# A change to a kernel

A Trainium2 kernel in raw Bass. Each change is traced through the code before it is run; then its result is given, and at the end why.

## The inputs

The reference program's inputs, by name, type and shape:

~~~text
x: float32 [128, 32, 256]
ctx_1024: float32 [128, 257, 256]
L0_xattn_Wq: float32 [256, 256]
L0_xattn_bq: float32 [256]
L0_xattn_Wk: float32 [256, 256]
L0_xattn_bk: float32 [256]
L0_xattn_Wv: float32 [256, 256]
L0_xattn_bv: float32 [256]
L0_xattn_Wo: float32 [256, 256]
L0_xattn_bo: float32 [256]
L0_attn_w_Q: float32 [256, 256]
L0_attn_w_K: float32 [256, 256]
L0_attn_w_V: float32 [256, 256]
L0_ffn_router_w: float32 [8, 256]
L0_ffn_w_gate: float32 [8, 512, 256]
L0_ffn_w_up: float32 [8, 512, 256]
L0_ffn_w_down: float32 [8, 256, 512]
L1_xattn_Wq: float32 [256, 256]
L1_xattn_Wo: float32 [256, 256]
L1_attn_W_qkv: float32 [256, 3072]
L1_attn_W_out: float32 [1024, 256]
L1_ffn_weight: float32 [256, 256]
~~~

## The kernel

This version passes the check below. Parts that the changes do not touch are left out, as marked.

~~~python
from contextlib import ExitStack
import numpy as np
import concourse.bass as bass
from concourse import mybir
F32 = mybir.dt.float32
F32R = mybir.dt.float32r
BF16 = mybir.dt.bfloat16
U32 = mybir.dt.uint32
I32 = mybir.dt.int32
ALU = mybir.AluOpType
ACT = mybir.ActivationFunctionType
AX_X = mybir.AxisListType.X
P = 128
B, T, D = 128, 32, 256
S = 257
S_EVEN = S + 1
KD = D // P
H = 16
BPG = P // T
G = B * T // P
GPS = 4
SB = -(-S // 32)
SP = SB * 32
SG = G // GPS
# ... lines 25 to 28 left out
E, HID = 8, 512
KH = HID // P
W_GATE = KD * HID
W_EXPERT = 2 * W_GATE + KH * D
N_SPLIT = E * 2 * KD
N_TILES = 2 * B * T // P + E - 1
E_FIRST, E_SECOND = 3, 5
CHUNK, ROUTE_STEPS = 16, 13
READY = B - 25
# ... lines 38 to 43 stand in the diff
          "minus_half": GPS, "count": P, "from_end": 1}
ROUND = 1.5 * 2.0 ** 23
STAGES = ("x0", "s0", "moe", "x1", "s1")
CROSS = ("x0", "x1")
POOL_SPLIT = (("s1", "qkv0"), ("s1", "qkv2"), ("s1", "out"))
SELF = ("s0", "s1")
# ... lines 50 to 55 left out
    def at(self, *event):
        assert self.events[self.raised] == event, (self.name, self.events[self.raised], event)
        self.raised += 1
        return self.sem, self.by
class Engine:
    def __init__(self, do):
        self.do, self.seen = do, {}
    def wait_ge(self, count, *event):
        value = count.value[event]
        if self.seen.get(count.name, 0) < value:
            self.do.wait_ge(count.sem, value)
            self.seen[count.name] = value
# ... lines 68 to 73 left out
        before, self.emptied[slot] = self.emptied[slot], (count, *event)
# ... lines 75 to 82 left out
        self.var, self.rstd, self.xn = (count(f"{name}_{n}", grid(tags, range(SG))) for n in ("var", "rstd", "xn"))
        self.mean, self.shift = (count(f"{name}_{n}", grid(on_act, range(SG))) for n in ("mean", "shift"))
        self.T = count(f"{name}_T", grid(tags, range(SG), range(KD)))
class Signals:
    def __init__(self, nc, stack):
        def count(name, events, by=1):
            return Count(nc, stack, name, events, by)
# ... lines 90 to 121 left out
        self.inv, self.weighed, self.weighed_T, self.attn = (count(n, cross(p)) for n in ("inv", "weighed", "weighed_T", "attn"))
# ... lines 123 to 128 left out
        self.s_v = count("s_v", grid(("s1",), g, half))
        self.s_score, self.s_max, self.s_shift, self.s_exp, self.s_probT, self.s_inv, self.s_pv, self.s_out = (
            count("s_" + n, grid(SELF, g)) for n in ("score", "max", "shift", "exp", "probT", "inv", "pv", "out"))
# ... lines 132 to 153 left out
        self.r_qkv_ps = count("r_qkv_ps", [event for n in range(1 - GPS, G + V_LAG) for event in [
            *[("qk", m) for m in range((n + GPS - 1) * GPS, (n + GPS) * GPS) if m in blocks], *[("v", n - V_LAG, c) for c in half if n >= V_LAG]]])
        self.r_w, self.r_rot = count("r_w", grid(blocks)), count("r_rot", grid(blocks))
        self.r_moved = [count(f"r_moved{i}", grid(blocks[i::W_TILES], range(2)), 16) for i in range(W_TILES)]
        self.s_masked = count("s_masked", grid(g))
        self.a_hi, self.a_lo = (count("a_" + n, grid(g, (1, 0))) for n in ("hi", "lo"))
        self.a_o_ps, self.s_x1 = count("a_o_ps", grid(g)), count("s_x1", grid(g))
# ... lines 161 to 171 stand in the diff
        out = [(*head, x) for head in out for x in r]
    return out
def pieces_of(tag, name):
    return 2 if tag == "s1" else 1
def slot(b):
    return b % BPS // 8 * 8 + b % 2 * 4 + b % 8 // 2
def split_product(pe, out, lhs, rhs, pieces):
    steps = []
# ... lines 180 to 182 left out
    for n, (a, b) in enumerate(steps):
        last = pe.do.matmul(out, a, b, start=n == 0, stop=n == len(steps) - 1)
# ... lines 185 to 190 left out
class Weight(Split):
# ... lines 192 to 197 left out
        self.columns = int(np.prod(shape[1:])) // len(stages)
    def load(self, sp):
        for i, stage in enumerate(self.stages):
            sp.do.dma_start(stage[:, 0:self.columns], self.dram[:, i * self.columns:(i + 1) * self.columns]).then_inc(
                *self.s.w_in[self.tag, self.name].at(i))
    def split_hi(self, act, *some):
        for i, stage in enumerate(self.stages):
# ... lines 205 to 208 left out
            act.do.activation(self.hi[:, c], stage[:, 0:self.columns], ACT.Copy).then_inc(*self.s.w_hi.at(self.tag, self.name, i))
    def split_lo(self, engine, *some):
        for i, stage in enumerate(self.stages):
# ... lines 212 to 216 left out
            engine.do.tensor_tensor(self.lo[:, c], stage[:, 0:self.columns], self.hi[:, c].bitcast(F32), ALU.subtract).then_inc(
                *self.lo_done.at(self.tag, self.name, i))
    def await_split(self, pe):
        last = len(self.stages) - 1
        pe.wait_ge(self.s.w_hi, self.tag, self.name, last)
        pe.wait_ge(self.lo_done, self.tag, self.name, last)
    def part(self, k, c0, c1):
        return self.pair(lambda t: t[:, k * self.width + c0:k * self.width + c1])
class LayerNorm:
    def __init__(self, nc, stack, s, tag, X, consts, dest, buffers=1, on_act=False, tiles=None, held=1):
        self.s, self.tag, self.X, self.consts, self.dest, self.held = s, tag, X, consts, dest, held
# ... lines 228 to 230 left out
        self.mv = t("mean_var", [P, held * GPS, 2])
        self.var = t("var", [P, held * GPS])
        self.rstd = self.var if held > 1 else t("rstd", [P, GPS])
        self.minus_mean = t("minus_mean", [P, held * GPS]) if on_act else None
        self.shift = (self.minus_mean if held > 1 else t("shift", [P, GPS])) if on_act else None
        self.xn = [t(f"xn{i}", [P, GPS, D]) for i in range(buffers)]
    def rows(self, i):
        return self.xn[i % len(self.xn)][:, :, :]
    def own(self, i):
        return slice(i % self.held * GPS, (i % self.held + 1) * GPS)
    def take_stats(self, dve, i, j):
        c, tag, own = self.c, self.tag, self.own(i)
        dve.do.bn_stats(self.stats[:, j, :], self.X[:, GPS * i + j, :]).then_inc(*c.stats.at(tag, i, j))
        dve.wait_ge(c.stats, tag, i, j)
        dve.do.bn_aggr(self.mv[:, own.start + j, :], self.stats[:, j, :]).then_inc(*c.aggr.at(tag, i, j))
        if j == GPS - 1:
            dve.wait_ge(c.aggr, tag, i, j)
            if self.on_act and i >= self.held:
                dve.wait_ge(c.xn if self.held > 1 else c.shift, tag, i - self.held)
            dve.do.tensor_scalar(self.var[:, own], self.mv[:, own, 1], LN_EPS, None, ALU.add).then_inc(*c.var.at(tag, i))
            if self.on_act:
                dve.do.tensor_scalar(self.minus_mean[:, own], self.mv[:, own, 0], -1.0, None, ALU.mult).then_inc(*c.mean.at(tag, i))
    def root(self, pool, i):
        c, tag, own = self.c, self.tag, self.own(i)
        pool.wait_ge(c.var, tag, i)
        if self.on_act and i >= self.held:
            pool.wait_ge(c.xn, tag, i - self.held)
        pool.do.tensor_tensor(self.rstd[:, own], self.var[:, own], self.consts["minus_half"][:, :], ALU.pow).then_inc(*c.rstd.at(tag, i))
        if self.on_act:
            pool.wait_ge(c.rstd, tag, i)
            pool.wait_ge(c.mean, tag, i)
            pool.do.tensor_tensor(self.shift[:, own], self.minus_mean[:, own], self.rstd[:, own], ALU.mult).then_inc(*c.shift.at(tag, i))
    def scale(self, dve, i):
        c, tag, first = self.c, self.tag, self.own(i).start
        dve.wait_ge(c.rstd, tag, i)
        if i >= len(self.xn):
            dve.wait_ge(c.T, tag, i - len(self.xn), KD - 1)
# ... lines 268 to 271 left out
        ins.then_inc(*c.xn.at(tag, i))
    def scale_on_act(self, act, i, some=range(GPS)):
        c, tag, first = self.c, self.tag, self.own(i).start
        act.wait_ge(c.shift, tag, i)
        if i >= len(self.xn):
            act.wait_ge(c.T, tag, i - len(self.xn), KD - 1)
        for j in some:
            n = first + j
            ins = act.do.activation(self.rows(i)[:, j, :], self.X[:, GPS * i + j, :], ACT.Identity, bias=self.shift[:, n:n + 1],
                                    scale=self.rstd[:, n:n + 1])
        if some[-1] == GPS - 1:
            ins.then_inc(*c.xn.at(tag, i))
    def turn_to(self, pe, i, k, bank, emptied):
        pe.wait_ge(self.c.xn, self.tag, i)
# ... lines 286 to 290 left out
    def turn(self, pe, i, k, ring):
        bank, emptied = ring.take(("xT", i, k), self.s.xT_lo, self.tag, i, k)
        self.turn_to(pe, i, k, bank, emptied)
    def at(self, t, i, k):
        return t[:, k, :] if t.shape[2] == GPS * P else t[:, k, i * GPS * P:(i + 1) * GPS * P]
# ... lines 296 to 308 left out
class Gates:
# ... lines 310 to 336 left out
        at = (KD * e + k % KD) * HID
# ... lines 338 to 341 left out
    def fetch(self, sp, w, e):
        sp.wait_ge(self.s.gate_left, N_SPLIT - 1, "lo")
        begin, down, end = e * W_EXPERT, e * W_EXPERT + 2 * W_GATE, (e + 1) * W_EXPERT
# ... lines 345 to 349 left out
class Ready:
    END = 229344
    def __init__(self, nc, s, X, consts, mats):
# ... lines 353 to 358 left out
        def part(at, size, k):
# ... lines 360 to 371 left out
    def turn(self, pe, k, banks):
        bank, emptied = banks.take(("ready", k), self.s.t_xT, 0, k)
        self.ln.turn_to(pe, 0, k, bank, emptied)
    def keep_turned(self, act, k, banks):
        act.wait_ge(self.ln.c.T, "s0", 0, k)
        act.do.activation(self.xT[:, k, :], banks["ready", k][:, :], ACT.Copy).then_inc(*self.s.t_xT.at(0, k))
# ... lines 378 to 386 left out
        for begin, end in ((0, self.EARLY * KD * S), (2 * ctx + y + 6 * wide, 2 * ctx + y + 6 * wide + KD * D)):
# ... lines 388 to 418 left out
class CrossAttention:
    def __init__(self, nc, stack, s, tag, X, ctx, consts, mats, biases, first, share=None, y_out=None, x_left=None, gates=None, opening=None, ready=None):
        self.s, self.tag, self.X, self.ctx, self.consts, self.biases, self.first = s, tag, X, ctx, consts, biases, first
# ... lines 422 to 438 left out
        self.inv = [sb(f"inv{i}", [P, 2, HG]) for i in range(2)]
# ... lines 440 to 457 left out
        self.banks = Ring([stack.enter_context(nc.psum_tensor(f"ps_{i}_{tag}", [P, 512], F32)) for i in range(3)])
# ... lines 459 to 556 left out
    def tensor(self, pe):
        s, tag, w, banks = self.s, self.tag, self.w, self.banks
# ... lines 559 to 576 left out
        def project_v(b, j):
            bank, emptied = banks.take(("v", b, j), s.v, tag, b, j)
            pe.wait_ge(s.ctx_hi, tag, b)
            pe.wait_ge(s.ctx_lo, tag, b)
            pe.wait_ge(s.pad, tag)
            w["v"].await_split(pe)
            if emptied:
                pe.wait_ge(*emptied)
            split_product(pe, bank[:, 0:S_EVEN], lambda k: w["v"].part(k, j * P, (j + 1) * P),
                          lambda k: self.ctxT[b % 3].pair(lambda t: t[:, k, 0:S_EVEN]), KD).then_inc(*s.v_ps.at(b, j))
        def scores(b):
# ... lines 588 to 614 left out
        def project_out(a):
# ... lines 616 to 672 left out
        s, tag, banks = self.s, self.tag, self.banks
# ... lines 674 to 768 left out
    def vector(self, dve):
        s, tag, banks = self.s, self.tag, self.banks
# ... lines 771 to 819 left out
        def add_out(g):
            dve.wait_ge(s.o_ps, tag, g // 2)
            dve.do.tensor_tensor(self.X[:, g, :], self.X[:, g, :], banks["o", g][:, 0:D], ALU.add).then_inc(*s.x_out.at(tag, g))
# ... lines 823 to 923 left out
    def gpsimd(self, pool):
        s, tag = self.s, self.tag
        def ctx_lo(b):
# ... lines 927 to 931 left out
            pool.do.tensor_tensor(self.ctxT[b % 3].lo[:, :, 0:S], self.ctx_in[g % 2][:, j, :, :],
                                  self.ctxT[b % 3].hi[:, :, 0:S].bitcast(F32), ALU.subtract).then_inc(*s.ctx_lo.at(tag, b))
# ... lines 934 to 993 left out
class SelfSoftmax:
# ... lines 995 to 1000 left out
    def scores(self, pe, g, q_k):
        s, R = self.s, self.order.R
        if g:
            pe.wait_ge(s.s_masked, g - 1)
        for heads, q, k in q_k(g):
            for b in range(BPG):
                for r in range(R):
                    ins = pe.do.matmul(self.score[b * T:(b + 1) * T, r, heads, :], q(b, r), k(b, r), start=True, stop=True)
        ins.then_inc(*s.s_score.at("s1", g))
    def mask(self, dve, g):
        s, t, e = self.s, self.t, g % 2
        shifted = t["shifted"][0][:, :]
        dve.wait_ge(s.s_score, "s1", g)
        if g:
            dve.wait_ge(s.s_exp, "s1", g - 1)
        for r in range(self.order.R):
            ins = dve.do.scalar_tensor_tensor(out=self.cell(shifted)[:, r], in0=self.score[:, r], scalar=self.scale,
                                              in1=self.bound.unsqueeze(1).to_broadcast([P, self.order.NH, T]), op0=ALU.mult, op1=ALU.min)
        ins.then_inc(*s.s_masked.at(g))
# ... lines 1020 to 1036 stand in the diff
        dve.wait_ge(s.s_exp, "s1", g)
        dve.do.reciprocal(t["inv"][e][:, :], t["sums"][e][:, :]).then_inc(*s.s_inv.at("s1", g))
        dve.wait_ge(s.s_inv, "s1", g)
        dve.do.tensor_tensor(by_head(t["prob"][0][:, :]), by_head(t["prob"][0][:, :]),
                             t["inv"][e][:, :].unsqueeze(2).to_broadcast([P, H, T]), ALU.mult).then_inc(*s.s_even.at(g))
        dve.wait_ge(s.s_even, g)
        if g >= 2:
            dve.wait_ge(s.s_pv, "s1", g - 2)
        dve.do.transpose(t["probT"][e][:, :], t["prob"][0][:, :]).then_inc(*s.s_probT.at("s1", g))
    def weigh(self, pe, g, out, v, dv):
        s, probT = self.s, self.t["probT"][g % 2]
        pe.wait_ge(s.s_probT, "s1", g)
# ... lines 1049 to 1056 left out
        ins.then_inc(*s.s_pv.at("s1", g))
# ... lines 1058 to 1065 left out
        self.end = nc.sbuf_base + E * W_EXPERT * 4
        self.tile = stack.enter_context(nc.sbuf_tensor("w_moe", [P, E * W_EXPERT], F32))
    def place(self, name, shape):
        at, self.free = self.free, self.free + -(-int(np.prod(shape[1:])) * 4 // 32) * 32
        assert self.free <= self.end
        return self.nc.alloc_sbuf_tensor_at(name, shape, F32, offset=at)
class SelfAttention0:
    def __init__(self, nc, stack, s, X, consts, ready, w):
        self.s, self.X, self.consts = s, X, consts
# ... lines 1075 to 1085 left out
        self.inv = [sb(f"inv{i}", [P, H]) for i in range(2)]
        self.add = [sb(f"add{i}", [P, D]) for i in range(2)]
# ... lines 1088 to 1102 left out
    def turn(self, pe, i, k, banks):
        bank, emptied = banks.take(("xT", i, k), self.s.t_xT, i, k)
        self.ln.turn_to(pe, i, k, bank, emptied)
    def keep_turned(self, act, i, k, banks):
        act.wait_ge(self.ln.c.T, "s0", i, k)
        if i >= 2:
            act.wait_ge(self.s.t_ps["v"], "s0", i - 2, KD - 1)
        act.do.activation(self.xT[i % 2][:, k, :], banks["xT", i, k][:, :], ACT.Copy).then_inc(*self.s.t_xT.at(i, k))
# ... lines 1111 to 1141 left out
    def scores(self, pe, g):
# ... lines 1143 to 1156 left out
    def find_max(self, dve, g):
# ... lines 1158 to 1160 left out
        dve.do.tensor_reduce(self.neg_max[e][:, :, :], src, AX_X, ALU.max, negate=True).then_inc(*s.s_max.at("s0", g))
# ... lines 1162 to 1166 left out
    def exponent(self, act, g):
        s, e = self.s, g % 2
        act.wait_ge(s.s_shift, "s0", g)
        if g >= 2:
            act.wait_ge(s.s_probT, "s0", g - 2)
        act.do.activation(self.prob[e][:, :, :, :], self.shifted[e][:, :, :, :], ACT.Exp).then_inc(*s.s_exp.at("s0", g))
# ... lines 1173 to 1179 left out
    def weigh(self, pe, g):
# ... lines 1181 to 1200 left out
    def add_out(self, pool, g):
        pool.wait_ge(self.s.s_out, "s0", g)
        pool.do.tensor_tensor(self.X[:, g, :], self.X[:, g, :], self.add[g % 2][:, :], ALU.add).then_inc(*self.s.s_x0.at(g))
class Router:
    def __init__(self, nc, stack, s, X, consts, mats, kept, xn_out, x_left):
        self.s, self.X, self.consts, self.mats, self.kept, self.xn_out, self.x_left = s, X, consts, mats, kept, xn_out, x_left
# ... lines 1207 to 1214 left out
        self.top, self.which, self.which_f = sb("top", [P, GPS, 8]), sb("which", [P, GPS, 8], U32), sb("which_f", [P, GPS, 2])
# ... lines 1216 to 1229 left out
    def turn(self, pe, i, k, banks):
        bank, emptied = banks.take(("rows", i, k), self.s.m_xT, i, k)
        self.ln.turn_to(pe, i, k, bank, emptied)
    def keep_turned(self, act, i, k, banks):
        act.wait_ge(self.ln.c.T, "moe", i, k)
        if i >= 2:
            act.wait_ge(self.s.logit_ps, i - 2)
        act.do.activation(self.xT[i % 2][:, k, :], banks["rows", i, k][:, :], ACT.Copy).then_inc(*self.s.m_xT.at(i, k))
# ... lines 1238 to 1250 left out
    def exponent(self, act, i):
        act.wait_ge(self.s.route, i, 2)
        act.do.activation(self.prob[:, :, :], self.logit[:, :, :], ACT.Exp).then_inc(*self.s.route_exp.at(i))
    def shift(self, dve, i, banks):
# ... lines 1255 to 1302 left out
        self.s, self.consts, self.both = s, consts, both
# ... lines 1304 to 1310 left out
    def count(self, pe, i, banks):
        bank, emptied = banks.take(("count", i), self.s.plan, "placed", i)
        pe.wait_ge(self.s.route, i, ROUTE_STEPS - 1)
        if emptied:
            pe.wait_ge(*emptied)
        out = bank[:, 0:(GPS + 1) * E]
        for d in range(GPS + 1):
            ins = pe.do.matmul(out, (self.ones if d else self.below)[:, :],
                               self.both[:, i, GPS - d:2 * GPS + 1 - d, :].rearrange("p g e -> p (g e)"), start=d == 0, stop=d == GPS)
        ins.then_inc(*self.s.counted.at(i))
# ... lines 1321 to 1332 left out
class SelfAndRouter:
# ... lines 1334 to 1337 left out
        self.banks = Ring([stack.enter_context(nc.psum_tensor(f"ps_{i}_s0", [P, 512], F32)) for i in range(2)])
        assert nc.sbuf_base <= ready.limit
    def steps(self):
        for g in range(G + 2 * GPS - 1):
            i, j = g // GPS, g % GPS
            now = g if g < G else None
            after = i + 1 if i + 1 < SG else None
            rows = i - 1 if 0 <= i - 1 < SG else None
            routed = i - 2 if 0 <= i - 2 < SG else None
            yield g, now, j, after, rows, routed
# ... lines 1348 to 1351 left out
        for g, now, j, after, rows, routed in self.steps():
# ... lines 1353 to 1369 left out
        a, router, banks = self.self, self.router, self.banks
# ... lines 1371 to 1373 left out
        for g, now, j, after, rows, routed in self.steps():
# ... lines 1375 to 1398 left out
        a, router, banks = self.self, self.router, self.banks
# ... lines 1400 to 1404 left out
        for g, now, j, after, rows, routed in self.steps():
# ... lines 1406 to 1425 left out
        a, router, banks = self.self, self.router, self.banks
# ... lines 1427 to 1433 left out
        for g, now, j, after, rows, routed in self.steps():
# ... lines 1435 to 1469 left out
        for g, now, j, after, rows, routed in self.steps():
# ... lines 1471 to 1476 left out
class Experts:
    def __init__(self, nc, stack, s, X, consts, gates, routed, places, w, xn_out, y_out, load_next):
        self.nc, self.s, self.consts, self.gates, self.hot, self.places, self.load_next = (
            nc, s, consts, gates, routed.hot, places, load_next)
# ... lines 1481 to 1508 left out
        self.banks = Ring([ps(str(i)) for i in range(4)])
# ... lines 1510 to 1512 left out
    def tensor(self, pe):
        s, banks = self.s, self.banks
# ... lines 1515 to 1578 left out
        for t in range(N_TILES + 1):
            before = base
# ... lines 1581 to 1592 left out
        s, banks = self.s, self.banks
# ... lines 1594 to 1620 left out
    def vector(self, dve):
        s, banks = self.s, self.banks
        def prefix(shift, n, *name):
            now, moved = slice(E, 2 * E), slice(E - shift, 2 * E - shift)
# ... lines 1625 to 1627 left out
        def plan():
# ... lines 1629 to 1646 left out
            dve.do.tensor_reduce(self.slot[:, :], self.at_own[:, :, :, :].rearrange("p n g e -> p (n g) e"), AX_X, ALU.add).then_inc(
                *s.plan.at("slot"))
            dve.wait_ge(s.plan, "slot")
            dve.do.tensor_scalar(self.tile_f[:, :], self.slot[:, :], 1.0 / P, (P / 2 - 0.5) / P, ALU.mult, ALU.subtract).then_inc(
                *s.plan.at("tile_f"))
            dve.wait_ge(s.plan, "tile_f")
            dve.do.tensor_scalar(self.tile[:, :], self.tile_f[:, :], ROUND, ROUND, ALU.add, ALU.subtract).then_inc(*s.plan.at("tile"))
# ... lines 1654 to 1656 left out
        def plan_experts():
            ends = self.ends[1][0:1, E:].unsqueeze(1).to_broadcast([1, N_TILES, E])
            tiles = self.consts["count"][0:1, 0:N_TILES].unsqueeze(2).to_broadcast([1, N_TILES, E])
            dve.do.tensor_tensor(self.passed[:, :, :], tiles, ends, ALU.is_ge).then_inc(*s.plan.at("passed"))
            dve.wait_ge(s.plan, "passed")
            dve.do.tensor_reduce(self.owner[:, :], self.passed[:, :, :], AX_X, ALU.add).then_inc(*s.plan.at("owner"))
# ... lines 1663 to 1680 left out
        def decode():
# ... lines 1682 to 1686 left out
            dve.do.tensor_tensor(self.pair[:, :], self.over[:, :], code[:, 0:N_TILES], ALU.subtract).then_inc(*s.plan.at("pair"))
# ... lines 1688 to 1695 left out
        dve.do.tensor_copy(self.numbers[:, :], self.consts["count"][:, :]).then_inc(*s.plan.at("zero"))
# ... lines 1697 to 1702 left out
        def x_lo(t):
# ... lines 1704 to 1707 left out
            dve.do.tensor_tensor(x.lo[:, :, :], banks["x", t][:, 0:D].rearrange("p (k q) -> p k q", q=P), x.hi[:, :, :].bitcast(F32),
                                 ALU.subtract).then_inc(*s.x_in_lo.at(t))
# ... lines 1710 to 1726 left out
    def gpsimd(self, pool):
        s = self.s
        def fetch(t):
            pool.wait_ge(s.plan, "from_token")
            for i in range(2):
                pool.wait_ge(s.xn_left[i], SG - 2 + i, "xn")
# ... lines 1733 to 1751 left out
class BitLinear:
    def __init__(self, nc, stack, s, X, consts, weight, banks, out):
        self.s, self.X, self.consts, self.weight, self.banks, self.out = s, X, consts, weight, banks, out
# ... lines 1755 to 1760 left out
        self.stats, self.mv = sb("stats", [P, G, 6]), sb("mv", [P, G, 2])
        self.var, self.rstd, self.minus_mean, self.shift, self.top, self.inv, self.back = (
            sb(n, [P, G]) for n in ("var", "rstd", "minus_mean", "shift", "top", "inv", "back"))
        self.xn = [sb(f"xn{i}", [P, GPS, D]) for i in range(2)]
# ... lines 1765 to 1773 stand in the diff
        if emptied:
            pe.wait_ge(*emptied)
        pe.do.matmul(bank[:, 0:1], self.consts["ones"][:, :], self.row[:, :], start=True, stop=True).then_inc(*self.s.bit_sum.at())
    def sum_rows(self, dve):
        dve.wait_ge(self.s.bit_w_in)
        dve.do.tensor_reduce(self.row[:, :], self.w32[:, :], AX_X, ALU.add, apply_absolute_value=True).then_inc(*self.s.bit_w.at(0))
    def quantise_weight(self, dve):
# ... lines 1781 to 1785 left out
        dve.do.reciprocal(self.inv_scale[:, :], self.wscale[:, :]).then_inc(*s.bit_w.at(2))
        dve.wait_ge(s.bit_w, 2)
        dve.do.tensor_scalar(w32[:, :], w32[:, :], self.inv_scale[:, 0:1], ROUND, ALU.mult, ALU.add).then_inc(*s.bit_w.at(3))
        dve.wait_ge(s.bit_w, 3)
        dve.do.tensor_scalar(w32[:, :], w32[:, :], ROUND, 1.0, ALU.subtract, ALU.min).then_inc(*s.bit_w.at(4))
        dve.wait_ge(s.bit_w, 4)
        dve.do.tensor_scalar(self.wq[:, :], w32[:, :], -1.0, None, ALU.max).then_inc(*s.bit_w.at(5))
    def take_stats(self, dve, g):
        s = self.s
        dve.wait_ge(s.s_x1, g)
# ... lines 1796 to 1848 stand in the diff
            ins = pe.do.transpose(bank[:, k * P:(k + 1) * P], self.xn[g // GPS % 2][:, g % GPS, k * P:(k + 1) * P],
                                  self.consts["ident"][:, :])
        ins.then_inc(*self.s.bit_T.at(g))
    def keep_turned(self, act, g):
        act.wait_ge(self.s.bit_T, g)
        if g >= 3:
            act.wait_ge(self.s.bit_y_ps, g - 3)
        act.do.activation(self.zT[g % 3][:, :], self.banks["z", g][:, 0:D], ACT.Copy).then_inc(*self.s.bit_zT.at(g))
    def product(self, pe, g):
        bank, emptied = self.banks.take(("bit_y", g), self.s.bit_x, g)
        pe.wait_ge(self.s.bit_zT, g)
        pe.wait_ge(self.s.bit_w, 5)
        if emptied:
            pe.wait_ge(*emptied)
        for k in range(KD):
            ins = pe.do.matmul(bank[:, 0:D], self.zT[g % 3][:, k * P:(k + 1) * P], self.wq[:, k * D:(k + 1) * D],
                               start=k == 0, stop=k == KD - 1)
# ... lines 1866 to 1872 stand in the diff
    def __init__(self, nc, stack, s, X, consts, mats, out, opening):
        self.s, self.X, self.consts = s, X, consts
        tag = self.tag = "s1"
# ... lines 1876 to 1881 left out
        self.NB = F1 // 512
# ... lines 1883 to 1889 left out
        self.banks = Ring([opening.ps[:, i, :] for i in range(HG)])
        self.out = halves[:, :, 256:512].rearrange("p b (n q) -> p b n q", q=T)
        self.soft = SelfSoftmax(s, order, self.t, halves[:, 0:R, 0:order.NH * T].rearrange("p r (n q) -> p r n q", q=T),
                                D1 ** -0.5, consts["causal"][:, :])
        self.bit = BitLinear(nc, stack, s, X, consts, mats["bit"], self.banks, out)
# ... lines 1895 to 1904 left out
    def cell(self, m):
        n, part, a = m // QK, m % QK // GPS, m % GPS
        return self.cells[:, a * GPS:(a + 1) * GPS, part, :] if n % 2 else self.cells[:, a * GPS + part, :, :]
    def cell_of(self, g, m):
        n, of, part, a = g // GPS, g % GPS, m // GPS, m % GPS
        return self.cells[:, a * GPS + of, part, :] if n % 2 else self.cells[:, a * GPS + part, of, :]
# ... lines 1911 to 1923 stand in the diff
                if m >= W_TILES:
                    sp.wait_ge(s.r_rot, m - W_TILES)
                for x in range(2):
                    sp.do.dma_start(self.moved[e][x::2, :], self.w_tiles[e][1 - x::2, :]).then_inc(*s.r_moved[e].at(m, x))
# ... lines 1928 to 1936 stand in the diff
            n, i, c = m // QK, m % QK // (QK // 2), m % (QK // 2)
            bank, emptied = banks.take(("qk", m), s.r_w, m)
            if m < len(banks.tiles):
# ... lines 1940 to 1946 left out
        def project_v(g, c):
            n, j = g // GPS, g % GPS
            bank, emptied = banks.take(("v", g, c), s.s_v, tag, g, c)
            self.ln.await_turned(pe, n)
            if emptied:
                pe.wait_ge(*emptied)
            self.wqkv[2].await_split(pe)
            split_product(pe, bank[:, :], lambda k: self.xT[n % 2].pair(lambda a: a[:, k, j * P:(j + 1) * P]),
                          lambda k: self.wqkv[2].part(k, c * 512, (c + 1) * 512), KD).then_inc(*s.r_qkv_ps.at("v", g, c))
        def q_k(g):
            at = lambda m: (lambda b, r: self.cell_of(g, m)[r * D1:(r + 1) * D1, b * T:(b + 1) * T])
            return [(n, at(n), at(QK // 2 + n)) for n in range(self.soft.order.NH)]
        def project_out(g):
            bank, emptied = banks.take(("o", g), s.s_x1, g)
            pe.wait_ge(s.a_hi, g, 0)
            pe.wait_ge(s.a_lo, g, 0)
            if emptied:
                pe.wait_ge(*emptied)
# ... lines 1965 to 1971 stand in the diff
                pe.wait_ge(s.r_rot, (g - 1) // GPS * QK + QK - 1)
                if g >= 3:
                    pe.wait_ge(s.a_lo, g - 3, 0)
                self.soft.scores(pe, g - 1, q_k)
# ... lines 1976 to 1997 stand in the diff
            for k in range(KD):
                if i >= 2:
                    act.wait_ge(s.r_qkv_ps, "v", (i - 1) * GPS - 1, self.NB - 1)
                self.ln.keep_hi(act, i, k, banks, self.xT[i % 2])
        def keep_v(g, c):
            act.wait_ge(s.r_qkv_ps, "v", g, c)
            if g >= 2:
                act.wait_ge(s.s_pv, tag, g - 2)
            act.do.activation(self.v[g % 2][:, c * 512:(c + 1) * 512], banks["v", g, c][:, :], ACT.Copy).then_inc(
                *s.s_v.at(tag, g, c))
        def attn_hi(g, c):
            act.wait_ge(s.s_pv, tag, g)
            if g:
                act.wait_ge(s.a_o_ps, g - 1)
# ... lines 2012 to 2020 stand in the diff
                self.soft.exponent(act, g - 1)
            if out:
                attn_hi(g - 2, 1)
                attn_hi(g - 2, 0)
            if now:
                keep_v(g - V_LAG, 0)
# ... lines 2027 to 2036 stand in the diff
            for k in range(KD):
                if i >= 2:
                    dve.wait_ge(s.r_qkv_ps, "v", (i - 1) * GPS - 1, self.NB - 1)
                self.ln.keep_lo(dve, i, k, banks, self.xT[i % 2])
        def rotate(m):
            by_batch = lambda a: a.rearrange("p (n q) -> p n q", q=T)
            n, part, bank = m // QK, m % QK // GPS, banks["qk", m]
            dve.wait_ge(s.r_qkv_ps, "qk", m)
            if n:
                dve.wait_ge(s.s_score, tag, (n - 1) * GPS + part)
            cos = self.consts["cos"].unsqueeze(1).unsqueeze(1).to_broadcast([P, GPS, BPG, T])
            dve.do.tensor_tensor(self.cell(m).rearrange("p g (b q) -> p g b q", q=T),
                                 bank[:, :].rearrange("p (g b q) -> p g b q", g=GPS, q=T), cos, ALU.mult)
            if m >= W_TILES:
# ... lines 2051 to 2056 stand in the diff
                dve.wait_ge(s.a_o_ps, g - 1)
# ... lines 2058 to 2064 stand in the diff
                self.bit.quantise_weight(dve)
            if before:
                self.soft.mask(dve, g - 1)
# ... lines 2068 to 2071 left out
            if out:
                attn_lo(g - 2, 1)
                attn_lo(g - 2, 0)
            if before:
                self.soft.divide(dve, g - 1)
# ... lines 2077 to 2096 stand in the diff
            e, cell = m % W_TILES, self.cell(m)
# ... lines 2098 to 2104 stand in the diff
            for m in self.blocks(g):
# ... lines 2106 to 2113 stand in the diff
            return stack.enter_context(nc.sbuf_tensor(name, shape, F32))
        s = Signals(nc, stack)
        X = sb("X", [P, G, D])
        table = sb("constants", list(a["tables"].shape))
        starts = np.cumsum([0, *TABLES.values()])
        consts = {n: table[:, c:c + w] for (n, w), c in zip(TABLES.items(), starts.tolist())}
# ... lines 2120 to 2122 left out
        pe, dve, act, pool, sp = Engine(nc.tensor), Engine(nc.vector), Engine(nc.scalar), Engine(nc.gpsimd), Engine(nc.sync)
# ... lines 2124 to 2177 left out
    rows = np.arange(P)
# ... lines 2179 to 2192 left out
        "count": np.tile(rows, (P, 1)),
# ... lines 2194 to 2199 left out
def lay_out(i):
    def pieces(m):
        return m.reshape(m.shape[0] // P, P, m.shape[1]).transpose(1, 0, 2)
    def columns(head, d):
        return (head * XD + d).reshape(-1)
# ... lines 2205 to 2239 left out
    rows = r.results[0]["out"].transpose(1, 0, 2).reshape(B, T, D)
    return rows[np.argsort(BATCHES)]
~~~

## The check

Each version is built for the chip and then run in the instruction-level simulator with its race detector on. The run must end, and the outputs must be finite and agree with the reference within bounds. A version can fail by a data race, a semaphore race, a deadlock, NaN or inf, wrong values, a read of memory that it has not written, or a refusal by the build. The simulator fills memory that was never written with NaN and refuses most reads of bytes that still belong to an earlier tile. The race detector takes semaphore waits and drains, with what follows from them, as order. Queue order serves between TensorE's matmuls and transposes, except in the row-tile case below; on another engine it does not order a compute instruction's write after an earlier compute instruction's read, whatever the distance. It also counts as data races, when nothing orders them, two engines on one PSUM bank and 32-partition quadrant, reads included; two matmuls from different row tiles of one tiling mode into one bank and quadrant; and two Pool instructions in which different Q7 cores both read or both write the same 16 partitions, the cores being counted from each operand's start partition. A wait on an engine's compute instruction covers its earlier compute instructions. Most reads of SBUF or PSUM bytes last written under another tensor's name are refused, padding included.

## Change 1, to the kernel above

~~~diff
--- before.py
+++ after.py
@@ -38,6 +38,8 @@
 D1 = 64
 F1 = H * D1
 QK, W_TILES, V_LAG = 2 * F1 // P, 3, 1
+LAST = G - GPS
+BIT_UNITS = [range(g, g + GPS) for g in range(0, LAST, GPS)] + [range(g, g + 1) for g in range(LAST, G)]
 LN_EPS = 1e-5
 NEG_INF = -1e9
 TABLES = {"ident": P, "pair_scale": 2, "causal": T, "cos": T, "sin": T, "ones": P, "below": P,
@@ -161,11 +163,12 @@
         self.bit_w_in, self.bit_w, self.bit_sum = count("bit_w_in", [()], 16), count("bit_w", grid(range(6))), count("bit_sum", [()])
         self.bit_stats, self.bit_aggr, self.bit_T, self.bit_zT, self.bit_y_ps, self.bit_x = (
             count("bit_" + n, grid(g)) for n in ("stats", "aggr", "T", "zT", "y_ps", "x"))
-        self.bit_rstd = count("bit_rstd", grid(s, ("rstd", "shift")))
+        units = range(len(BIT_UNITS))
+        self.bit_rstd = count("bit_rstd", grid(units, ("rstd", "shift")))
         self.bit_var, self.bit_xn, self.bit_top, self.bit_a, self.bit_inv, self.bit_back, self.bit_z0, \
-            self.bit_z1, self.bit_z = (count("bit_" + n, grid(s)) for n in (
+            self.bit_z1, self.bit_z = (count("bit_" + n, grid(units)) for n in (
                 "var", "xn", "top", "a", "inv", "back", "z0", "z1", "z"))
-        self.stored = count("stored", grid(s), 16)
+        self.stored = count("stored", grid(units), 16)
 def grid(*ranges):
     out = [()]
     for r in ranges:
@@ -1020,17 +1023,18 @@
         dve.wait_ge(s.s_masked, g)
         dve.do.tensor_reduce(self.stat(t["neg_max"][e][:, :]), self.cell(shifted), AX_X, ALU.max, negate=True).then_inc(
             *s.s_max.at("s1", g))
-    def exponent(self, act, g):
+    def exponent(self, act, g, heads=range(H)):
         s, t, e = self.s, self.t, g % 2
         act.wait_ge(s.s_max, "s1", g)
         if g:
             act.wait_ge(s.s_probT, "s1", g - 1)
             act.wait_ge(s.s_inv, "s1", g - 1)
-        for n in range(H):
+        for n in heads:
             own = slice(n * T, (n + 1) * T)
             ins = act.do.activation(t["prob"][0][:, own], t["shifted"][0][:, own], ACT.Exp, bias=t["neg_max"][e][:, n:n + 1],
                                     accum_out=t["sums"][e][:, n:n + 1])
-        ins.then_inc(*s.s_exp.at("s1", g))
+        if heads[-1] == H - 1:
+            ins.then_inc(*s.s_exp.at("s1", g))
     def divide(self, dve, g):
         s, t, e = self.s, self.t, g % 2
         by_head = lambda a: a.rearrange("p (h q) -> p h q", q=T)
@@ -1765,9 +1769,16 @@
         self.zT = [sb(f"zT{i}", [P, D], BF16) for i in range(3)]
     def load(self, sp):
         sp.do.dma_start(self.w32[:, :], self.weight.rearrange("p a b -> p (a b)")).then_inc(*self.s.bit_w_in.at())
-    def store(self, sp, i):
-        sp.wait_ge(self.s.bit_x, i * GPS + GPS - 1)
-        sp.do.dma_start(self.out[:, i * GPS:(i + 1) * GPS, :], self.X[:, i * GPS:(i + 1) * GPS, :]).then_inc(*self.s.stored.at(i))
+    def store(self, sp, u):
+        sp.wait_ge(self.s.bit_x, BIT_UNITS[u][-1])
+        sp.do.dma_start(self.out[:, self.columns(u), :], self.X[:, self.columns(u), :]).then_inc(*self.s.stored.at(u))
+    def unit(self, g):
+        return min(g // GPS, LAST // GPS) + max(g - LAST, 0)
+    def columns(self, u):
+        return slice(BIT_UNITS[u][0], BIT_UNITS[u][-1] + 1)
+    def rows(self, u):
+        first, last = BIT_UNITS[u][0], BIT_UNITS[u][-1]
+        return self.xn[first // GPS % 2][:, first % GPS:last % GPS + 1, :]
     def sum_weight(self, pe):
         bank, emptied = self.banks.take("bit_w", self.s.bit_w, 1)
         pe.wait_ge(self.s.bit_w, 0)
@@ -1796,53 +1807,54 @@
         dve.do.bn_stats(self.stats[:, g, :], self.X[:, g, :]).then_inc(*s.bit_stats.at(g))
         dve.wait_ge(s.bit_stats, g)
         dve.do.bn_aggr(self.mv[:, g, :], self.stats[:, g, :]).then_inc(*s.bit_aggr.at(g))
-        if g % GPS == GPS - 1:
-            sg = slice(g - GPS + 1, g + 1)
+        u = self.unit(g)
+        if g == BIT_UNITS[u][-1]:
+            sg = self.columns(u)
             dve.wait_ge(s.bit_aggr, g)
             dve.do.tensor_scalar(self.minus_mean[:, sg], self.mv[:, sg, 0], -1.0, None, ALU.mult)
-            dve.do.tensor_scalar(self.var[:, sg], self.mv[:, sg, 1], LN_EPS, None, ALU.add).then_inc(*s.bit_var.at(g // GPS))
-    def root(self, pool, i):
-        sg = slice(i * GPS, (i + 1) * GPS)
-        pool.wait_ge(self.s.bit_var, i)
-        pool.do.tensor_tensor(self.rstd[:, sg], self.var[:, sg], self.consts["minus_half"][:, :], ALU.pow).then_inc(
-            *self.s.bit_rstd.at(i, "rstd"))
-        pool.wait_ge(self.s.bit_rstd, i, "rstd")
+            dve.do.tensor_scalar(self.var[:, sg], self.mv[:, sg, 1], LN_EPS, None, ALU.add).then_inc(*s.bit_var.at(u))
+    def root(self, pool, u):
+        sg = self.columns(u)
+        pool.wait_ge(self.s.bit_var, u)
+        pool.do.tensor_tensor(self.rstd[:, sg], self.var[:, sg], self.consts["minus_half"][:, 0:len(BIT_UNITS[u])], ALU.pow).then_inc(
+            *self.s.bit_rstd.at(u, "rstd"))
+        pool.wait_ge(self.s.bit_rstd, u, "rstd")
         pool.do.tensor_tensor(self.shift[:, sg], self.minus_mean[:, sg], self.rstd[:, sg], ALU.mult).then_inc(
-            *self.s.bit_rstd.at(i, "shift"))
-    def scale_on_act(self, act, i):
-        s, xn = self.s, self.xn[i % 2]
-        act.wait_ge(s.bit_rstd, i, "shift")
-        if i >= 2:
-            act.wait_ge(s.bit_T, (i - 1) * GPS - 1)
-        for j in range(GPS):
-            g = i * GPS + j
+            *self.s.bit_rstd.at(u, "shift"))
+    def scale_on_act(self, act, u):
+        s, xn = self.s, self.rows(u)
+        act.wait_ge(s.bit_rstd, u, "shift")
+        if BIT_UNITS[u][-1] >= 2 * GPS:
+            act.wait_ge(s.bit_T, BIT_UNITS[u][-1] - 2 * GPS)
+        for j, g in enumerate(BIT_UNITS[u]):
             ins = act.do.activation(xn[:, j, :], self.X[:, g, :], ACT.Identity, bias=self.shift[:, g:g + 1],
                                     scale=self.rstd[:, g:g + 1])
-        ins.then_inc(*s.bit_xn.at(i))
-    def quantise(self, dve, i):
-        s, sg, xn = self.s, slice(i * GPS, (i + 1) * GPS), self.xn[i % 2]
-        dve.wait_ge(s.bit_xn, i)
-        dve.do.tensor_reduce(self.top[:, sg], xn[:, :, :], AX_X, ALU.max, apply_absolute_value=True).then_inc(*s.bit_top.at(i))
-        dve.wait_ge(s.bit_top, i)
-        dve.do.tensor_scalar(self.top[:, sg], self.top[:, sg], 1e-8, None, ALU.add).then_inc(*s.bit_a.at(i))
-        dve.wait_ge(s.bit_a, i)
-        dve.do.reciprocal(self.inv[:, sg], self.top[:, sg]).then_inc(*s.bit_inv.at(i))
+        ins.then_inc(*s.bit_xn.at(u))
+    def find_top(self, dve, u):
+        s, sg = self.s, self.columns(u)
+        dve.wait_ge(s.bit_xn, u)
+        dve.do.tensor_reduce(self.top[:, sg], self.rows(u), AX_X, ALU.max, apply_absolute_value=True).then_inc(*s.bit_top.at(u))
+        dve.wait_ge(s.bit_top, u)
+        dve.do.tensor_scalar(self.top[:, sg], self.top[:, sg], 1e-8, None, ALU.add).then_inc(*s.bit_a.at(u))
+        dve.wait_ge(s.bit_a, u)
+        dve.do.reciprocal(self.inv[:, sg], self.top[:, sg]).then_inc(*s.bit_inv.at(u))
         dve.do.tensor_scalar(self.back[:, sg], self.top[:, sg], self.wscale[:, 0:1], 1.0 / 127.0, ALU.mult, ALU.mult).then_inc(
-            *s.bit_back.at(i))
-        dve.wait_ge(s.bit_inv, i)
-        for j in range(GPS):
-            g = i * GPS + j
+            *s.bit_back.at(u))
+    def multiply(self, dve, u):
+        s, xn = self.s, self.rows(u)
+        dve.wait_ge(s.bit_inv, u)
+        for j, g in enumerate(BIT_UNITS[u]):
             ins = dve.do.tensor_scalar(xn[:, j, :], xn[:, j, :], self.inv[:, g:g + 1], 127.0, ALU.mult, ALU.mult)
-        ins.then_inc(*s.bit_z0.at(i))
-    def round_z(self, dve, i):
-        s, xn = self.s, self.xn[i % 2]
-        dve.wait_ge(s.bit_z0, i)
-        dve.do.tensor_scalar(xn[:, :, :], xn[:, :, :], 127.0, -128.0, ALU.min, ALU.max).then_inc(*s.bit_z1.at(i))
-        dve.wait_ge(s.bit_z1, i)
-        dve.do.tensor_scalar(xn[:, :, :], xn[:, :, :], ROUND, ROUND, ALU.add, ALU.subtract).then_inc(*s.bit_z.at(i))
+        ins.then_inc(*s.bit_z0.at(u))
+    def round_z(self, dve, u):
+        s, xn = self.s, self.rows(u)
+        dve.wait_ge(s.bit_z0, u)
+        dve.do.tensor_scalar(xn, xn, 127.0, -128.0, ALU.min, ALU.max).then_inc(*s.bit_z1.at(u))
+        dve.wait_ge(s.bit_z1, u)
+        dve.do.tensor_scalar(xn, xn, ROUND, ROUND, ALU.add, ALU.subtract).then_inc(*s.bit_z.at(u))
     def turn(self, pe, g):
         bank, emptied = self.banks.take(("z", g), self.s.bit_zT, g)
-        pe.wait_ge(self.s.bit_z, g // GPS)
+        pe.wait_ge(self.s.bit_z, self.unit(g))
         if emptied:
             pe.wait_ge(*emptied)
         for k in range(KD):
@@ -1866,7 +1878,7 @@
         ins.then_inc(*self.s.bit_y_ps.at(g))
     def add(self, dve, g):
         dve.wait_ge(self.s.bit_y_ps, g)
-        dve.wait_ge(self.s.bit_back, g // GPS)
+        dve.wait_ge(self.s.bit_back, self.unit(g))
         dve.do.scalar_tensor_tensor(out=self.X[:, g, :], in0=self.banks["bit_y", g][:, 0:D], scalar=self.back[:, g:g + 1],
                                     in1=self.X[:, g, :], op0=ALU.mult, op1=ALU.add).then_inc(*self.s.bit_x.at(g))
 class SelfAttention1:
@@ -1911,13 +1923,16 @@
     def blocks(self, g):
         return [m for m in range((g + GPS - 1) * GPS, (g + GPS) * GPS) if m < SG * QK]
     def steps(self):
-        for g in range(1 - GPS, G + 2 + 2 * GPS):
+        for g in range(1 - GPS, LAST + 1):
             n, part = divmod(g + GPS - 1, GPS)
-            done, jd = divmod(g - GPS - 2, GPS)
-            yield g, 0 <= g - V_LAG < G, 1 <= g <= G, 2 <= g < G + 2, n + 1, part, done, jd, g - GPS - 5
+            yield g, g - V_LAG >= 0, g >= 1, g >= 2, n + 1, part, g - GPS - 5
+    def end(self):
+        return range(LAST + 1, G + 1)
+    def ends_at(self, g):
+        return [u for u, groups in enumerate(BIT_UNITS) if groups[-1] == g]
     def sync(self, sp):
         s = self.s
-        for g, now, before, out, n, part, done, jd, last in self.steps():
+        for g, now, before, out, n, part, last in self.steps():
             for m in self.blocks(g):
                 e = m % W_TILES
                 sp.wait_ge(s.r_w, m)
@@ -1928,9 +1943,11 @@
             if g == -1:
                 self.wout.load(sp)
                 self.bit.load(sp)
-            if 0 <= last < G and last % GPS == GPS - 1:
-                self.bit.store(sp, last // GPS)
-        sp.wait_ge(s.stored, SG - 1)
+            for u in self.ends_at(last):
+                self.bit.store(sp, u)
+        for u in range(self.bit.unit(LAST - GPS - 1), len(BIT_UNITS)):
+            self.bit.store(sp, u)
+        sp.wait_ge(s.stored, len(BIT_UNITS) - 1)
     def tensor(self, pe):
         s, tag, banks = self.s, self.tag, self.banks
         def project(m):
@@ -1965,7 +1982,12 @@
             self.wout.await_split(pe)
             split_product(pe, bank[:, 0:D], lambda k: self.attnT.pair(lambda a: a[:, k * P:(k + 1) * P]),
                           lambda k: self.wout.part(k, 0, D), F1 // P).then_inc(*s.a_o_ps.at(g))
-        for g, now, before, out, n, part, done, jd, last in self.steps():
+        def weigh(g):
+            pe.wait_ge(s.s_v, tag, g, self.NB - 1)
+            if g + 1 < G:
+                pe.wait_ge(s.s_masked, g + 1)
+            self.soft.weigh(pe, g, self.out, self.v[g % 2], D1)
+        for g, now, before, out, n, part, last in self.steps():
             if g == 2:
                 self.bit.sum_weight(pe)
             if before:
@@ -1976,22 +1998,55 @@
             for m in self.blocks(g):
                 project(m)
             if out:
-                pe.wait_ge(s.s_v, tag, g - 2, self.NB - 1)
-                if before:
-                    pe.wait_ge(s.s_masked, g - 1)
-                self.soft.weigh(pe, g - 2, self.out, self.v[g % 2], D1)
+                weigh(g - 2)
             if now:
                 project_v(g - V_LAG, 0)
                 project_v(g - V_LAG, 1)
             if n < SG and part == 3:
                 for k in range(KD):
                     self.ln.turn(pe, n, k, banks)
-            if 0 <= last < G:
+            if last >= 0:
                 self.bit.turn(pe, last)
             if out:
                 project_out(g - 2)
-            if 0 <= last < G:
+            if last >= 0:
                 self.bit.product(pe, last)
+        bit = self.bit
+        for g in self.end():
+            if g == G:
+                bit.turn(pe, LAST - GPS - 1)
+            pe.wait_ge(s.a_lo, g - 3, 0)
+            self.soft.scores(pe, g - 1, q_k)
+            if g - V_LAG < G:
+                project_v(g - V_LAG, 0)
+            if g == G:
+                bit.product(pe, LAST - GPS - 1)
+            weigh(g - 2)
+            if g - V_LAG < G:
+                project_v(g - V_LAG, 1)
+            if g < G:
+                bit.turn(pe, g - GPS - 5)
+                project_out(g - 2)
+                bit.product(pe, g - GPS - 5)
+        bit.turn(pe, LAST - 4)
+        bit.turn(pe, LAST - 3)
+        project_out(G - 2)
+        bit.product(pe, LAST - 4)
+        bit.product(pe, LAST - 3)
+        weigh(G - 1)
+        bit.turn(pe, LAST - 2)
+        bit.turn(pe, LAST - 1)
+        project_out(G - 1)
+        bit.product(pe, LAST - 2)
+        bit.product(pe, LAST - 1)
+        bit.turn(pe, LAST)
+        bit.turn(pe, LAST + 1)
+        bit.product(pe, LAST)
+        bit.product(pe, LAST + 1)
+        bit.turn(pe, LAST + 2)
+        bit.product(pe, LAST + 2)
+        bit.turn(pe, LAST + 3)
+        bit.product(pe, LAST + 3)
     def scalar(self, act):
         s, tag, banks = self.s, self.tag, self.banks
         def prepare(i):
@@ -2012,9 +2067,9 @@
             act.do.activation(self.attn_part(self.attnT.hi, c), self.out_part(c), ACT.Copy).then_inc(*s.a_hi.at(g, c))
         for w in self.wqkv[1:]:
             w.split_hi(act)
-        for g, now, before, out, n, part, done, jd, last in self.steps():
-            if 0 <= done < SG and jd == 1:
-                self.bit.scale_on_act(act, done)
+        for g, now, before, out, n, part, last in self.steps():
+            for u in self.ends_at(g - 4):
+                self.bit.scale_on_act(act, u)
             if g == 1:
                 self.wout.split_hi(act)
             if before:
@@ -2027,10 +2082,40 @@
                 keep_v(g - V_LAG, 1)
             if n < SG and part == 3:
                 prepare(n)
-            if 0 <= last < G:
+            if last >= 0:
                 self.bit.keep_turned(act, last)
             if 1 < n < SG and part == 2:
                 self.ln.scale_on_act(act, n)
+        bit = self.bit
+        for g in self.end():
+            if g == G:
+                bit.keep_turned(act, LAST - GPS - 1)
+            self.soft.exponent(act, g - 1, range(H // 2))
+            attn_hi(g - 2, 1)
+            attn_hi(g - 2, 0)
+            self.soft.exponent(act, g - 1, range(H // 2, H))
+            if g - V_LAG < G:
+                keep_v(g - V_LAG, 0)
+                keep_v(g - V_LAG, 1)
+            if g < G:
+                bit.keep_turned(act, g - GPS - 5)
+            if g == LAST + 2:
+                bit.scale_on_act(act, bit.unit(LAST - 1))
+            if g == LAST + 3:
+                bit.scale_on_act(act, bit.unit(LAST))
+        bit.keep_turned(act, LAST - 4)
+        bit.keep_turned(act, LAST - 3)
+        bit.scale_on_act(act, bit.unit(LAST + 1))
+        attn_hi(G - 1, 1)
+        attn_hi(G - 1, 0)
+        bit.scale_on_act(act, bit.unit(LAST + 2))
+        bit.keep_turned(act, LAST - 2)
+        bit.keep_turned(act, LAST - 1)
+        bit.keep_turned(act, LAST)
+        bit.keep_turned(act, LAST + 1)
+        bit.scale_on_act(act, bit.unit(LAST + 3))
+        bit.keep_turned(act, LAST + 2)
+        bit.keep_turned(act, LAST + 3)
     def vector(self, dve):
         s, tag, banks = self.s, self.tag, self.banks
         def prepare(i):
@@ -2051,6 +2136,9 @@
                 dve.wait_ge(s.r_moved[m % W_TILES], m - W_TILES, 1)
             sin = self.consts["sin"].unsqueeze(1).to_broadcast([P, GPS * BPG, T])
             dve.do.tensor_tensor(by_batch(self.w_tiles[m % W_TILES][:, :]), by_batch(bank[:, :]), sin, ALU.mult).then_inc(*s.r_w.at(m))
+        def add_out(g):
+            dve.wait_ge(s.a_o_ps, g)
+            dve.do.tensor_tensor(self.X[:, g, :], self.X[:, g, :], banks["o", g][:, 0:D], ALU.add).then_inc(*s.s_x1.at(g))
         def attn_lo(g, c):
             dve.wait_ge(s.s_pv, tag, g)
             if g:
@@ -2058,7 +2146,7 @@
             dve.wait_ge(s.a_hi, g, c)
             dve.do.tensor_tensor(self.attn_part(self.attnT.lo, c), self.out_part(c), self.attn_part(self.attnT.hi, c).bitcast(F32),
                                  ALU.subtract).then_inc(*s.a_lo.at(g, c))
-        for g, now, before, out, n, part, done, jd, last in self.steps():
+        for g, now, before, out, n, part, last in self.steps():
             if g == 1:
                 self.bit.sum_rows(dve)
             if g == 2:
@@ -2077,20 +2165,63 @@
             if 1 < n < SG and part < 2:
                 for i in (2 * part, 2 * part + 1):
                     self.ln.take_stats(dve, n, i)
-            if 0 <= done < SG and jd == 1:
-                self.bit.quantise(dve, done)
-            if 0 <= done < SG and jd == 2:
-                self.bit.round_z(dve, done)
+            for u in self.ends_at(g - 4):
+                self.bit.find_top(dve, u)
+                self.bit.multiply(dve, u)
+            for u in self.ends_at(g - 5):
+                self.bit.round_z(dve, u)
             if n < SG and part == 3:
                 prepare(n)
-            if 0 <= g - 3 < G:
+            if g >= 3:
                 self.bit.take_stats(dve, g - 3)
             if out:
-                dve.wait_ge(s.a_o_ps, g - 2)
-                dve.do.tensor_tensor(self.X[:, g - 2, :], self.X[:, g - 2, :], banks["o", g - 2][:, 0:D], ALU.add).then_inc(
-                    *s.s_x1.at(g - 2))
-            if 0 <= last < G:
+                add_out(g - 2)
+            if last >= 0:
                 self.bit.add(dve, last)
+        bit = self.bit
+        for g in self.end():
+            self.soft.mask(dve, g - 1)
+            if g == LAST + 3:
+                bit.find_top(dve, bit.unit(LAST - 1))
+            if g == G:
+                bit.round_z(dve, bit.unit(LAST - 1))
+            attn_lo(g - 2, 1)
+            attn_lo(g - 2, 0)
+            if g == LAST + 3:
+                bit.multiply(dve, bit.unit(LAST - 1))
+            if g == G:
+                bit.add(dve, LAST - GPS - 1)
+                bit.find_top(dve, bit.unit(LAST))
+                bit.multiply(dve, bit.unit(LAST))
+                bit.round_z(dve, bit.unit(LAST))
+            self.soft.divide(dve, g - 1)
+            if g == LAST + 1:
+                bit.take_stats(dve, g - 3)
+            add_out(g - 2)
+            bit.take_stats(dve, g - 2)
+            if g < G:
+                bit.add(dve, g - GPS - 5)
+        bit.add(dve, LAST - 4)
+        bit.add(dve, LAST - 3)
+        attn_lo(G - 1, 1)
+        attn_lo(G - 1, 0)
+        bit.find_top(dve, bit.unit(LAST + 1))
+        bit.multiply(dve, bit.unit(LAST + 1))
+        bit.round_z(dve, bit.unit(LAST + 1))
+        add_out(G - 1)
+        bit.take_stats(dve, G - 1)
+        bit.find_top(dve, bit.unit(LAST + 2))
+        bit.multiply(dve, bit.unit(LAST + 2))
+        bit.round_z(dve, bit.unit(LAST + 2))
+        bit.add(dve, LAST - 2)
+        bit.add(dve, LAST - 1)
+        bit.add(dve, LAST)
+        bit.add(dve, LAST + 1)
+        bit.find_top(dve, bit.unit(LAST + 3))
+        bit.multiply(dve, bit.unit(LAST + 3))
+        bit.round_z(dve, bit.unit(LAST + 3))
+        bit.add(dve, LAST + 2)
+        bit.add(dve, LAST + 3)
     def gpsimd(self, pool):
         s = self.s
         def rotate(m):
@@ -2098,7 +2229,7 @@
             pool.wait_ge(s.r_w, m)
             pool.wait_ge(s.r_moved[e], m, 1)
             pool.do.tensor_tensor(cell, cell, self.moved[e][:, :].rearrange("p (g q) -> p g q", g=GPS), ALU.add).then_inc(*s.r_rot.at(m))
-        for g, now, before, out, n, part, done, jd, last in self.steps():
+        for g, now, before, out, n, part, last in self.steps():
             if g == 1:
                 self.wqkv[2].split_lo(pool)
                 self.wout.split_lo(pool)
@@ -2106,8 +2237,10 @@
                 rotate(m)
             if 1 < n < SG and part == 1:
                 self.ln.root(pool, n)
-            if 0 <= g - 3 < G and (g - 3) % GPS == GPS - 1:
-                self.bit.root(pool, (g - 3) // GPS)
+            for u in self.ends_at(g - 3):
+                self.bit.root(pool, u)
+        for u in range(self.bit.unit(LAST - 1), len(BIT_UNITS)):
+            self.bit.root(pool, u)
 def build(nc, a, out):
     with ExitStack() as stack:
         def sb(name, shape):
~~~

### Trace

1. The hunks, in order.
   - Constants: `LAST = 28`. `BIT_UNITS` has seven ranges of four (groups 0..27) and four single groups 28..31, 11 units in all.
   - Signals: `bit_rstd`, `bit_var` through `bit_z`, and `stored` are counted per unit.
   - `SelfSoftmax.exponent`: takes a `heads` range and raises `s_exp` only with head 15.
   - `BitLinear`: `store`, `root`, `scale_on_act` and `round_z` go by unit; `quantise` becomes `find_top` and `multiply`. Slots are `xn[first // GPS % 2]`.
   - `steps()`: runs g = -3..28; `end()` gives 29..32; `ends_at` gives the units whose last group is g.
   - `sync`: the last stores follow the loop.
   - `tensor`: an end loop with `turn`, `scores`, `project_v`, `weigh`, `project_out`, `product`, then a straight tail.
   - `scalar`, `vector`: matching end loops and tails; `gpsimd`: only a tail of `root` calls.

2. Unit arithmetic. `unit(27)` = min(6,7)+0 = 6, `unit(28)` = 7, `unit(31)` = 7+3 = 10. `columns(6)` = 24..27 and `rows(7)` = `xn[1][:, 0:1, :]`. `minus_half` is cut to `0:len(BIT_UNITS[u])`, matching 4 or 1 columns. Shapes agree.

3. Do events come in the order that `at` asserts? `v` pairs run to group 27 at g = 28 (`g - V_LAG`), then 28..31 in the end loop. `bit_stats`: at g = 28 group 25, at g = 29 groups 26 and 27, at 30, 31, 32 groups 28, 29, 30, and the tail 31. `stored`: the main loop reaches last = 28-9 = 19, so unit 4, and the tail starts at `unit(23)` = 5. Pool's loop raises unit 5 at g = 26 (ends_at(23)); its tail starts at `unit(27)` = 6. All in order.

4. Slot reuse of `xn`. Unit 7 (group 28) overwrites group 20's row: `act.wait_ge(s.bit_T, BIT_UNITS[u][-1] - 2 * GPS)` waits for group 20. Unit 6 waits for group 19. An early unit such as 2 (last 11) waits for group 3, which is all of unit 0. Closed by that line.

5. What orders `scores` after the rotated cells? In the main loop: `pe.wait_ge(s.r_rot, (g - 1) // GPS * QK + QK - 1)`. First trip, g = 1: block 15. Middle, g = 13: 12//4·16+15 = 63. Last, g = 28: 27//4 = 6, so block 111. The end loop at g = 29 has only `pe.wait_ge(s.a_lo, g - 3, 0)` and then `self.soft.scores(pe, g - 1, q_k)`, for group 28. The old loop would have waited there for 28//4·16+15 = 127. That wait has gone.

6. Are the cells that group 28 reads written late? `cell_of(28, m)` has n = 7 and m = 0..15, so blocks 112..127. `blocks(g)` is (g+3)·4 up to (g+4)·4: g = 25 gives 112..115 and g = 28 gives 124..127. At step 28 VectorE multiplies by cos into the cell, raises `r_w`, SP moves the tile with two DMAs, and Pool does `pool.do.tensor_tensor(cell, cell, self.moved[e]...` raising `r_rot`. TensorE reads these same bytes as operands in `scores(28)`, one step later.

7. Does another wait cover Pool's `r_rot` 127 indirectly?
   - `a_lo(26, 0)` is VectorE's work of step 28. `attn_lo` waits for `s_pv`, a product of group 25 and `a_hi`; none of these comes from Pool's block 124..127 additions.
   - `s_masked(27)`, inside `scores`, is VectorE's mask of group 27, whose scores read n = 6 cells.
   - VectorE's `rotate` waits for `r_qkv_ps`, `s_score` and `r_moved` of block m - 3. `r_moved` is SP's DMA, not Pool's addition. SP itself waits for `r_rot` m - 3, so moving block 127 implies at most block 124, and VectorE only waits for the move of m - 3 = 124, implying block 121.
   - Ring waits for `qk` banks are on `r_w`, VectorE's.
   - `bit.turn` of group 19 needs unit 4. Even unit 5's `root` was issued by Pool at step 26, where blocks 116..119 are rotated; unit 6's root is after Pool's loop, and `bit_z` of unit 6 is waited for by TensorE only after `scores(31)`.
   So blocks 125..127 at least are not ordered before `scores(28)`. Unseen lines of `project` run on TensorE before Pool could finish block 127, since Pool needs `r_w` 127, which needs `project(127)`; they cannot supply the wait for it. `project_v`, `turn`, `project_out` and `product` are printed and none names `r_rot`. `weigh(26)` has some lines left out, but is a product of older groups' probabilities and V.

8. Does the simulator meet this, or something earlier? The Trainium skill's architecture overview states that the engines run in parallel and synchronise only through semaphores, so TensorE's read and Pool's read-modify-write are concurrent. The chain to `r_rot` 127 crosses VectorE, a DMA and Pool. The overlap is a data race on SBUF whichever comes first, and an early read would also take half-rotated keys.

9. Deadlock in the end, with a ring of four (`HG` is left out; four follows from eight banks with four in `halves`, if so)? At g = 32 the takes are z23, v31/0, y23, v31/1. y23 replaces o29, emptied by `add_out(29)` at g = 31; v31/1 replaces y22, emptied by `add(22)` at g = 31. VectorE's `attn_lo(30)` needs `weigh(30)`, which needs `s_masked(31)`, first in its step. `add(23)` needs product 23, before `weigh(30)` on TensorE. In the tail z27 replaces o30, emptied by `add_out(30)` in g = 32; z29 replaces o31, emptied by `add_out(31)`, which precedes `find_top` of unit 9. No cycle appears.

10. PSUM banks shared by scores and `out`. In `weigh`, `if g + 1 < G: pe.wait_ge(s.s_masked, g + 1)` holds TensorE off VectorE's mask read; ScalarE's `attn_hi` waits for `s_pv`, hence after the mask. `scores` waits for `a_lo(g - 3, 0)`. `weigh(31)` follows `project_out(30)`, which waits for `a_lo(30, 0)`. Closed.

11. The split `exponent`: the second half repeats the waits, already met, and `s_exp` is raised after head 15; a wait on it covers the earlier instructions of ScalarE. Closed. `quantise` split: `multiply` still waits for `bit_inv`, and `add` for `bit_back`. Closed.

12. Weighing. The build and event order hold, and no cycle is found. The dropped `r_rot` wait leaves TensorE's reads in `scores(28)` unordered with Pool's writes of the last key blocks, on every schedule as the waits stand. The forecast is a data race on the cells of n = 7; wrong values would be only its consequence.

Verdict before the run: it fails with a data race (chance of passing: 4 in 100).

### Result

The version failed with a data race.

~~~text
RaceCondition: Single-core race (core 0)
READ(cells_s1) without proper synchronization with prior op WRITE(cells_s1) which is Pool instruction #755, but this READ is only synchronized with Pool instructions through #754.
Prior Instruction I-51787 :  PL TensorTensor wait:S[r_moved2]>=1312 out=[dt.float32@cells_s1_set+4352:[[8192, 128], [512, 4], [1, 128]]] in=[dt.float32@cells_s1_set+4352:[[8192, 128], [512, 4], [1, 128]], dt.float32@moved2_s1_set:[[512, 128], [1, 512]]] op=AluOpType.add  update:S[r_rot]++1
Current Instruction I-49971 :  PE Matmult out=[dt.float32@ps_halves_s1_set+64:[[2048, 32], [1, 32]]] in=[dt.float32@cells_s1_set+4352:[[8192, 64], [1, 32]], dt.float32@cells_s1_set+4096:[[8192, 64], [1, 32]]] start_tensor_calc=True stop_tensor_calc=True tile_size=(64, 32) tile_position=(0, 0) 
~~~

## Why change 1 failed

Another version passed the same check. Against the failing version:

~~~diff
--- before.py
+++ after.py
@@ -2015,6 +2015,7 @@
         for g in self.end():
             if g == G:
                 bit.turn(pe, LAST - GPS - 1)
+            pe.wait_ge(s.r_rot, SG * QK - 1)
             pe.wait_ge(s.a_lo, g - 3, 0)
             self.soft.scores(pe, g - 1, q_k)
             if g - V_LAG < G:
~~~

The change ends `steps()` at g = 28 and runs the scores of groups 28 to 31 in `end()`. The main loop's `pe.wait_ge(s.r_rot, (g - 1) // GPS * QK + QK - 1)` last waits for 6·16+15 = 111. At g = 29 the end loop waits for `a_lo` and then calls `self.soft.scores(pe, g - 1, q_k)` for group 28, which reads blocks 112 to 127. Before the change the same wait at g = 29 gave 127.

The message fits. Pool's wait on `r_moved2` of 1312 is 41·32, so the 41st block with m % 3 = 2, block 122. Its offset 4352 = 2·2048 + 2·128 is a = 2, part = 2. The read pair 4096 and 4352 is head index 2 of group 28, query block 114 and key block 122. TensorE is ordered only through #754, likely block 121.

The repair's `pe.wait_ge(s.r_rot, SG * QK - 1)` waits for 8·16−1 = 127, which covers all of Pool's additions. This is a cure. The deciding rule is the Trainium skill's: engines run in parallel and synchronise only through semaphores (architecture overview). A chip could therefore read a cell before or during Pool's in-place add.

The trace in hindsight. Steps 5 to 7 decided it: the last `r_rot` wait is 111, the lost one 127, and the indirect chain reaches block 121. The result confirms the missing order.

Step 7's "blocks 125..127 at least" understates its own 121: 122 to 124 are exposed too, and 122 is the one reported.

Step 9 rested on a guess of four banks, `HG` being left out; the passing version ends, so no deadlock arises there. Step 7's remarks on left-out lines of `project` and `weigh` also rested on unseen code.

To carry over. When a loop's last trips are peeled into separate code, list every wait of the old body and recompute its value for each peeled trip. Check in particular a wait whose value grows with the trip, as `r_rot` does from 111 to 127.
